# A change to a kernel

A Trainium2 kernel in raw Bass. Each change is traced through the code before it is run; then its result is given, and at the end why.

## The inputs

The reference program's inputs, by name, type and shape:

~~~text
x: float32 [4, 256, 256]
ctx_2048: float32 [4, 256, 256]
pos_BxS2: int32 [4, 256]
itok_BxS_4096_4607: int32 [4, 256]
L0_attn_wq: float32 [256, 256]
L0_attn_wk: float32 [256, 256]
L0_attn_wv: float32 [256, 256]
L0_attn_wo: float32 [256, 256]
L0_attn_fq1_w: float32 [16, 16]
L0_attn_fq1_b: float32 [16]
L0_attn_fq2_w: float32 [16, 16]
L0_attn_fq2_b: float32 [16]
L0_attn_fk1_w: float32 [16, 16]
L0_attn_fk1_b: float32 [16]
L0_attn_fk2_w: float32 [16, 16]
L0_attn_fk2_b: float32 [16]
L0_attn_norm_w: float32 [16]
L0_xattn_Wq: float32 [2048, 256]
L0_xattn_Wk: float32 [512, 256]
L0_xattn_Wv: float32 [512, 256]
L0_xattn_Wo: float32 [256, 2048]
L0_xattn_q_norm_w: float32 [128]
L0_xattn_k_norm_w: float32 [128]
L0_ffn_w_fc: float32 [640, 256]
L0_ffn_w_proj: float32 [256, 640]
L1_attn_in_proj_weight: float32 [1024, 256]
L1_attn_conv1d_weight: float32 [512, 4]
L1_attn_x_proj_weight: float32 [160, 512]
L1_attn_dt_proj_weight: float32 [512, 128]
L1_attn_dt_proj_bias: float32 [512]
L1_attn_A_log: float32 [512, 16]
L1_attn_D: float32 [512]
L1_attn_out_proj_weight: float32 [256, 512]
L1_xattn_Wq: float32 [256, 256]
L1_xattn_Wk: float32 [256, 256]
L1_xattn_Wv: float32 [256, 256]
L1_ffn_W_gate: float32 [16, 256]
L1_ffn_W_qkv: float32 [768, 256]
L2_attn_w_qkv: float32 [768, 256]
L2_attn_b_qkv: float32 [768]
L2_attn_w_out: float32 [256, 256]
L2_attn_b_out: float32 [256]
L2_xattn_Wq: float32 [256, 256]
L2_xattn_bq: float32 [256]
L2_xattn_Wkv: float32 [256, 512]
L2_xattn_bkv: float32 [512]
L2_xattn_Wp: float32 [256, 256]
L2_xattn_bp: float32 [256]
L2_ffn_router_w: float32 [8, 256]
L2_ffn_wg: float32 [8, 256, 256]
L2_ffn_wu: float32 [8, 256, 256]
L2_ffn_wd: float32 [8, 256, 256]
L3_attn_W_rvk: float32 [768, 256]
L3_attn_W_out: float32 [256, 256]
L3_attn_time_decay: float32 [256]
L3_attn_time_first: float32 [256]
L3_xattn_Wi: float32 [768, 16]
L3_xattn_bi: float32 [16]
L3_xattn_Wf: float32 [768, 16]
L3_xattn_bf: float32 [16]
L3_xattn_ln_scale: float32 [256]
L3_ffn_w_gate_up: float32 [2048, 256]
L3_ffn_w_down: float32 [256, 1024]
~~~

## The kernel

This version passes the check below. Parts that the changes do not touch are left out, as marked.

~~~python
from contextlib import ExitStack, contextmanager
import itertools
import numpy as np
import concourse.bass as bass
from concourse import mybir
P = 128
B, S, D = 4, 256, 256
TOK = B * S
NT = TOK // P
F32 = mybir.dt.float32
BF16 = mybir.dt.bfloat16
I32 = mybir.dt.int32
# ... lines 13 to 16 left out
AX = mybir.AxisListType
# ... lines 18 to 35 left out
def few(w, parts=P):
# ... lines 37 to 39 left out
def pack_weights(a):
# ... lines 41 to 61 left out
    L["L1_xattn"] = dict(wq=T("L1_xattn_Wq"), wk=channel_rows(np.ascontiguousarray(kv[:, 0].T)),
                         wv=channel_rows(np.ascontiguousarray(kv[:, 1].T)))
# ... lines 64 to 76 left out
    apart = np.zeros((16, 1), a["L3_xattn_bi"].dtype)
    L["L3_xattn"] = dict(wif=channel_rows(np.concatenate([a["L3_xattn_Wi"], np.zeros_like(a["L3_xattn_Wi"]),
                                                          a["L3_xattn_Wf"]], 1)),
                         bif=few(np.concatenate([a["L3_xattn_bi"].reshape(16, 1), apart,
# ... lines 81 to 84 left out
def shape_constants():
    p, j = np.arange(P)[:, None], np.arange(P)[None, :]
    f = np.float32
    inv_freq = (f(1.0) / np.power(f(10000.0), np.arange(0, P, 2, dtype=f) / f(P))).astype(f)
    return dict(
        ident=(p == j).astype(f),
        keep=(p <= j).astype(f),
        deny_q=np.where(j > p, f(NEG), f(0)),
# ... lines 93 to 98 stand in the diff
    at, n = {}, 0
    for k, v in parts.items():
        at[k] = (n, v.shape[1])
        n += v.shape[1]
    return np.ascontiguousarray(np.concatenate(list(parts.values()), 1).astype(np.float32, copy=False)), at
class Count:
# ... lines 105 to 112 left out
def places(g, ctx):
    def sb(name, shape, dtype=F32):
        g.count += 1
        return ctx.enter_context(g.nc.sbuf_tensor(f"{name}_{g.count}", shape, dtype))
    def pb(name, shape, dtype=F32):
        g.count += 1
        return ctx.enter_context(g.nc.psum_tensor(f"{name}_{g.count}", shape, dtype))
    return sb, pb
# ... lines 121 to 130 left out
def bcast(ap, n):
    return ap.unsqueeze(len(ap.shape)).to_broadcast([*ap.shape, n])
def mid(ap, n):
    return ap.unsqueeze(1).to_broadcast([ap.shape[0], n, *ap.shape[1:]])
# ... lines 135 to 138 left out
        sb, pb = places(g, ctx)
        ps = [pb(f"{name}_ps{i}", [P, 512]) for i in range(NB)]
# ... lines 141 to 183 left out
def put(g, dst, bias=None, scale=None):
    def store(e, ps):
        src = ps
        if len(dst.shape) == 3:
            src = ps.rearrange("p (a b) -> p a b", a=dst.shape[1])
# ... lines 189 to 199 left out
def channel_jobs(g, w, src, kt, m_tiles, store_of, tokens=TOK, m=P):
# ... lines 201 to 214 left out
def transpose_jobs(g, src, dst, tiles=NT, ct=2):
# ... lines 216 to 221 left out
def layer_norm(g, weights=None, out=None):
    nc = g.nc
    Y, X, XT = g.Y, g.X, g.XT
    with ExitStack() as ctx:
        sb, pb = places(g, ctx)
# ... lines 227 to 229 left out
        ps = [pb(f"ln_ps{i}", [P, 4, P]) for i in range(4)]
# ... lines 231 to 295 left out
        sb, pb = places(g, ctx)
# ... lines 297 to 324 left out
def out_residual(g, src, w, kt, bias=None, scale=None):
    nc = g.nc
    with ExitStack() as ctx:
        sb, pb = places(g, ctx)
        ps = [pb(f"res_ps{i}", [P, 256]) for i in range(4)]
        with stage(g, "res_product res_summed res_biased res_stats") as (block, product, summed, biased, stats_made):
            @block.tensor
            def _(pe):
                for i in range(NT):
                    if i >= 4:
                        pe.wait_ge(summed, i - 3)
# ... lines 336 to 354 left out
def L0_attn(g, W):
    nc = g.nc
    with ExitStack() as ctx:
        sb, pb = places(g, ctx)
        q1, kT = sb("q1", [P, 2, TOK]), sb("kT", [P, 2, TOK])
# ... lines 360 to 362 left out
        with ExitStack() as ctx2:
# ... lines 364 to 372 left out
            for w, src, dst, bc in ((W("fq1"), q0, q1, 0), (W("fk1"), k0, k1, 2)):
                for m in range(2):
                    for n in range(2):
                        part = slice(n * 512, n * 512 + 512)
# ... lines 377 to 385 left out
def feature_products(g, W, q0, q1, k0, k1, kT, fb):
    nc = g.nc
    with ExitStack() as ctx:
        sb, pb = places(g, ctx)
        ps = [pb(f"fp_ps{i}", [P, 512]) for i in range(4)]
        with stage(g, "fp_product fp_multiplied") as (block, product, multiplied):
            @block.tensor
            def _(pe):
                for i in range(8):
                    if i >= 4:
                        pe.wait_ge(multiplied, i - 3)
                    src, w = ((q0, W("fq2")), (k0, W("fk2")))[i // 4]
# ... lines 398 to 400 left out
            def _(dve):
                for i in range(8):
                    dve.wait_ge(product, i + 1)
                    a, dst, bc = ((q1, q1, 1), (k1, kT, 3))[i // 4]
                    m, part = i % 4 // 2, slice(i % 2 * 512, i % 2 * 512 + 512)
# ... lines 406 to 410 left out
def gqa(g, W, cos, sin):
# ... lines 412 to 415 left out
    N, U = 16 * B, 16 * B
    SCALE = 128 ** -0.5
    with ExitStack() as ctx:
        sb, pb = places(g, ctx)
        pj, pi = pb("gq_item", [P, 512]), pb("gq_item_t", [P, 4, P])
        sc = [pb(f"gq_s{i}", [P, 512]) for i in range(2)]
        pt = [pb(f"gq_t{i}", [P, 2, 256]) for i in range(2)]
        po, py = pb("gq_o", [P, 256]), pb("gq_y", [P, 2, 256])
# ... lines 424 to 453 left out
        with stage(g, "gq_proj gq_copied gq_weighted gq_sine gq_cosine gq_squared gq_reduced gq_rotated gq_mean "
# ... lines 455 to 461 left out
            def project(n):
# ... lines 463 to 465 left out
                if j < 8:
                    kt = j % 4
                    src, t, w = (g.CT, g.XT)[kt // 2], 2 * b + kt % 2, wk if j < 4 else wv
                else:
                    src, t, w = g.XT, 2 * b + j % 2, wq[:, :, (j - 8) // 2 * 512:(j - 8) // 2 * 512 + 512]
# ... lines 471 to 484 left out
            def scores(c):
                b, u = c // 16, c % 16
                nc.tensor.wait_ge(item_stored, 12 * b + 6 + 2 * (u // 4))
                for t in range(2):
                    if c >= 1:
                        nc.tensor.wait_ge(exped, 2 * (c - 1) + t + 1)
                    nc.tensor.matmul(sc[t][:, :], QT[:, u, t * P:t * P + P], KT[b % 2][:, u // 4, :],
                                     start=True, stop=True).then_inc(scored, 1)
# ... lines 493 to 503 left out
            def outputs(c):
                b, u = c // 16, c % 16
                nc.tensor.wait_ge(evac_v, c + 1)
                nc.tensor.wait_ge(evac_a, c + 1)
                if c >= 1:
                    nc.tensor.wait_ge(stored, c)
                for k in range(4):
                    last = nc.tensor.matmul(po[:, :], V[b % 2][:, k, u // 4 * P:u // 4 * P + P], prT[c % 2][:, k, :],
                                            start=(k == 0), stop=(k == 3))
                last.then_inc(out_ready, 1)
# ... lines 514 to 709 left out
        self.g, self.items, self.groups, self.coef, self.arrived = g, items, groups, coef, arrived
        sb, _ = places(g, ctx)
        n = max(groups) + 1
        self.count, self.ngroups = len(items), n
        self.part = sb("ta_part", [P, len(items)])
# ... lines 715 to 750 left out
        w, _, out = self.items[i]
# ... lines 752 to 761 left out
        sb, pb = places(g, ctx)
        tf = g.ternary.tf.rearrange("p (a b) -> p a b", a=2)
        tp = g.ternary.tp.rearrange("p (a b) -> p a b", a=5)
        sc, sall = g.ternary.scales, sb("ff_all", [P, 1])
        h = sb("ff_h", [P, 5, TOK])
        r = [sb(f"ff_r{i}", [P, 512]) for i in range(3)]
        ps = [pb(f"ff_ps{i}", [P, 512]) for i in range(3)]
        py = [pb(f"ff_y{i}", [P, 512]) for i in range(3)]
# ... lines 770 to 824 left out
        sb, pb = places(g, ctx)
# ... lines 826 to 832 left out
def selective_scan(g, W, delta, dx, xc, rows, bct, zs):
    nc = g.nc
    CT, NS, HT = 4, 16, 512
    U = 2 * NS * CT
    LAG = 4
    with ExitStack() as ctx:
        sb, pb = places(g, ctx)
# ... lines 840 to 947 left out
    G = B * 8
    wq, wk, wv = W("wq", 2), W("wk", 2), W("wv", 2)
    with ExitStack() as ctx:
        sb, pb = places(g, ctx)
        sc = [pb(f"bc_s{i}", [P, 512]) for i in range(4)]
        po = [pb(f"bc_o{i}", [P, S]) for i in range(2)]
# ... lines 954 to 959 left out
        kT, qT = ([sb(f"bc_{n}{i}", [P, 2, 16, P], BF16) for i in range(2)] for n in ("kT", "qT"))
# ... lines 961 to 1037 left out
            def out_turns(i):
                nc.tensor.wait_ge(out_stored, i + 1)
                if i >= 1:
                    nc.tensor.wait_ge(normed, i)
                for t in range(2):
                    last = nc.tensor.transpose(pt[:, t].rearrange("p h d -> p (h d)"), ob[i % 2][:, t * P:t * P + P],
                                               g.ident)
                last.then_inc(out_turned, 1)
# ... lines 1046 to 1130 left out
                def store_out(i):
                    dve.wait_ge(used, i + 1)
                    if i >= 2:
                        dve.wait_ge(out_turned, i - 1)
                    nc.vector.tensor_copy(ob[i % 2][:, :], po[i % 2][:, :]).then_inc(out_stored, 1)
# ... lines 1136 to 1186 left out
    U = B * 16
    wqkv, wg = W("wqkv", 2), W("wg", 2)
    with ExitStack() as ctx:
        sb, pb = places(g, ctx)
        sc = [pb(f"sh_s{i}", [P, 512]) for i in range(3)]
        ptb = [pb(f"sh_t{i}", [P, 512]) for i in range(2)]
        pt = [t[:, 0:384].rearrange("p (a b) -> p a b", a=3) for t in ptb]
        po = [pb(f"sh_o{i}", [P, S]) for i in range(2)]
        pot = pb("sh_ot", [P, 2, 4, 32])
        plg = pot[:].rearrange("p t h d -> p (t h d)")[:, 0:128].rearrange("p (t h) -> p t h", t=NT)
        qT, kT = sb("sh_q", [P, NT, 16, P], BF16), sb("sh_k", [P, NT, P], BF16)
# ... lines 1198 to 1235 left out
            def turn_keys(b):
                nc.tensor.wait_ge(kterms, b + 1)
                if b >= 2:
                    nc.tensor.wait_ge(kstored, b - 1)
                for t in range(2):
                    last = nc.tensor.transpose(po[b % 2][:, 64 * t:64 * t + 64].bitcast(BF16),
                                               kst[:, 2 * b + t].rearrange("p j d -> p (j d)"), g.ident_b)
                last.then_inc(kturned, 1)
# ... lines 1244 to 1281 left out
            def out_turns(i):
                nc.tensor.wait_ge(out_stored, i + 1)
                if i >= 1:
                    nc.tensor.wait_ge(normed, i)
                for t in range(2):
                    last = nc.tensor.transpose(pot[:, t].rearrange("p h d -> p (h d)"), ob[i % 2][:, t * P:t * P + P],
                                               g.ident)
                last.then_inc(out_turned, 1)
# ... lines 1290 to 1333 left out
                def store_keys(b):
                    act.wait_ge(kturned, b + 1)
                    nc.scalar.copy(kT[:, 2 * b:2 * b + 2, :].rearrange("p t n -> p (t n)"),
                                   po[b % 2][:, 0:P].bitcast(BF16)).then_inc(kstored, 1)
# ... lines 1338 to 1431 left out
                def store_out(i):
                    dve.wait_ge(used, i + 1)
                    if i >= 2:
                        dve.wait_ge(out_turned, i - 1)
                    nc.vector.tensor_copy(ob[i % 2][:, :], po[i % 2][:, :]).then_inc(out_stored, 1)
# ... lines 1437 to 1482 left out
        sb, pb = places(g, ctx)
        pj, sc, py = ([pb(f"si_{n}{i}", [P, 512]) for i in range(2)] for n in ("j", "s", "y"))
        pt, po = pb("si_t", [P, 2, S]), pb("si_o", [P, 2, S])
        qT, kT, oT = ([sb(f"si_{n}{i}", [P, 2, S]) for i in range(2)] for n in ("qT", "kT", "oT"))
# ... lines 1487 to 1510 left out
            def scores(b):
                nc.tensor.wait_ge(queries, 2 * b + 2)
                nc.tensor.wait_ge(keys, 2 * b + 2)
                if b >= 2:
                    nc.tensor.wait_ge(exped, 2 * b - 2)
                for t in range(2):
                    for k in range(2):
                        last = nc.tensor.matmul(sc[b % 2][:, t * S:t * S + S], qT[b % 2][:, k, t * P:t * P + P],
                                                kT[b % 2][:, k, :], start=(k == 0), stop=(k == 1))
                last.then_inc(scored, 1)
# ... lines 1521 to 1528 left out
            def outputs(b):
                nc.tensor.wait_ge(copied, b + 1)
                nc.tensor.wait_ge(values, b + 1)
                if b >= 1:
                    nc.tensor.wait_ge(stored, 2 * b)
                for c in range(2):
                    for k in range(2):
                        last = nc.tensor.matmul(po[:, c, :], v[b % 3][:, k, c * P:c * P + P], prT[b % 2][:, k, :],
                                                start=(k == 0), stop=(k == 1))
                last.then_inc(out_ready, 1)
# ... lines 1539 to 1621 left out
                def finish(b):
                    for t in range(2 * b, 2 * b + 2):
                        fin.add(t)
                    for t in range(2 * b, 2 * b + 2):
                        fin.observe(t)
# ... lines 1627 to 1646 left out
        sb, pb = places(g, ctx)
        qT, kT = sb("qT", [P, NT, 8, P], BF16), sb("kT", [P, NT, 8, P], BF16)
# ... lines 1649 to 1655 left out
    U = NT * 16
# ... lines 1657 to 1661 left out
        sb, pb = places(g, ctx)
        sc = [pb(f"qc_s{i}", [P, TOK]) for i in range(3)]
        po = [pb(f"qc_o{i}", [P, 256]) for i in range(2)]
# ... lines 1665 to 1692 left out
            def scores(u):
                t, h = u // 16, u % 16
                e = slice(64 * (h % 2), 64 * (h % 2) + 64)
                if u >= 3:
                    nc.tensor.wait_ge(exped, u - 2)
                for n in range(2):
                    last = nc.tensor.matmul(sc[u % 3][:, n * 512:n * 512 + 512], qT[e, t, h // 2, :],
                                            kT[e, 4 * n:4 * n + 4, h // 2, :], start=True, stop=True)
                last.then_inc(scored, 1)
            def outputs(u):
                t, h = u // 16, u % 16
                nc.tensor.wait_ge(turned[u % R], 16 * (u // R + 1))
                if h == 0 and t >= 2:
                    nc.tensor.wait_ge(normed, t - 1)
                for k in range(NT):
                    last = nc.tensor.matmul(po[t % 2][:, 16 * h:16 * h + 16], prT[u % R][:, k, :].bitcast(F16),
                                            vi[:, h // 8, k, 16 * (h % 8):16 * (h % 8) + 16], start=(k == 0), stop=(k == NT - 1))
                last.then_inc(used, 1)
# ... lines 1711 to 1801 left out
def experts_ahead(g, W, ctx, arrived):
    E = 8
    sb, _ = places(g, ctx)
    g.wgu, g.wd = sb("wgu", [P, E, 2, 512], BF16), sb("wd", [P, E, 2, 256], BF16)
    items = []
    for n, dst in (("wg", lambda e: g.wgu[:, e, :, 0:256]), ("wu", lambda e: g.wgu[:, e, :, 256:512]),
                   ("wd", lambda e: g.wd[:, e, :, :])):
# ... lines 1809 to 1812 left out
def L2_ffn(g, W, weights):
    nc = g.nc
    E = 8
    wgu, wd, sc, router = g.wgu, g.wd, g.ahead.scales, W("router", 2)
    with ExitStack() as ctx:
        sb, pb = places(g, ctx)
        inv, r, mx = sb("x_inv", [P, NT]), sb("x_r", [P, NT]), sb("x_mx", [P, NT])
        mask, prod, fac = sb("x_mask", [P, NT, E]), sb("x_prod", [P, 3, NT, E]), sb("x_fac", [P, 3, NT])
# ... lines 1821 to 1828 left out
        pgu, pt, py, px = ([pb(f"x_{n}{i}", [P, 512]) for i in range(2)] for n in ("pgu", "pt", "py", "px"))
# ... lines 1830 to 1927 left out
                def keep(i):
                    n, e = spreads[i]
                    act.wait_ge(spread, i + 1)
                    nc.scalar.copy(mb[:, e, n * 512:n * 512 + 512], buffer(i)[:, :]).then_inc(kept_act, 1)
# ... lines 1932 to 1996 left out
                def keep(i):
                    n, e = spreads[i]
                    dve.wait_ge(spread, i + 1)
                    nc.vector.tensor_copy(mb[:, e, n * 512:n * 512 + 512], buffer(i)[:, :]).then_inc(kept_dve, 1)
# ... lines 2001 to 2066 left out
def L3_attn(g, W, weights):
    nc = g.nc
    rvk, wout, td, tf = W("rvk", 2), W("wout", 2), W("td"), W("tf")
    HT = 512
    units = [(hf, m) for hf in range(2) for m in range(2)]
    with ExitStack() as ctx:
        sb, pb = places(g, ctx)
        kp = [pb(f"dm_k{i}", [P, HT]) for i in range(2)]
        vp = [pb(f"dm_vr{i}", [P, HT]) for i in range(4)]
        ps = [pb(f"dm_out{i}", [P, 256]) for i in range(2)]
# ... lines 2077 to 2082 left out
        before = lambda x, u: x[:, u, :, 0:S]
# ... lines 2084 to 2246 left out
def L3_xattn(g, W, weights):
    nc = g.nc
    U, G = B * 16, B * 4
    wif, bias, ln = W("wif", 6), W("bif"), W("ln")
    ahead = g.ahead
    with ExitStack() as ctx:
        sb, pb = places(g, ctx)
        sc = [pb(f"mc_s{i}", [P, 512]) for i in range(3)]
        pm = [pb(f"mc_m{i}", [P, 512]) for i in range(2)]
        po = [pb(f"mc_o{i}", [P, S]) for i in range(2)]
        pot = pb("mc_ot", [P, 2, 4, 32])
# ... lines 2258 to 2260 left out
        qm = [g.gap[:, 0:4096].rearrange("p (j c s) -> p j c s", j=8, c=2), sb("mc_qm", [P, 8, 2, S])]
        w = [g.gap[:, 4096 + 384 * i:4480 + 384 * i].rearrange("p (a b) -> p a b", a=3) for i in range(8)]
        E = [sb(f"mc_e{i}", [P, 384]) for i in range(3)]
# ... lines 2264 to 2266 left out
        parts = sb("mc_parts", [P, TOK], BF16)
        at, floor = sb("mc_at", [P, NT, 16]), sb("mc_floor", [P, NT, 16])
# ... lines 2269 to 2350 left out
            def out_turns(i):
                nc.tensor.wait_ge(out_stored, i + 1)
                if i >= 1:
                    nc.tensor.wait_ge(done, i)
                for t in range(2):
                    last = nc.tensor.transpose(pot[:, t].rearrange("p h d -> p (h d)"), ob[i % 2][:, t * P:t * P + P],
                                               g.ident)
                last.then_inc(out_turned, 1)
# ... lines 2359 to 2422 left out
                def store_out(i):
                    act.wait_ge(used, i + 1)
                    if i >= 2:
                        act.wait_ge(out_turned, i - 1)
                    nc.scalar.copy(ob[i % 2][:, :], po[i % 2][:, :]).then_inc(out_stored, 1)
# ... lines 2428 to 2580 left out
    sb, _ = places(g, ctx)
# ... lines 2582 to 2584 left out
    for group, (w, dst) in enumerate(((W("gu"), flat(g.wgu)), (W("dn"), flat(g.wdn)))):
# ... lines 2586 to 2590 left out
def L3_ffn(g, W, weights, result):
    nc = g.nc
    FF = 1024
    with ExitStack() as ctx:
        sb, pb = places(g, ctx)
        wgu, wdn, sc = g.wgu, g.wdn, g.ahead.scales
# ... lines 2597 to 2607 left out
        py = [pb(f"f3_y{i}", [P, 256]) for i in range(2)]
        with stage(g, "f3_cin f3_x_scaled f3_x_made f3_x_turned f3_x_stored f3_product f3_silu f3_h f3_chain f3_rounded f3_q "
# ... lines 2610 to 2614 left out
            def _(pe):
# ... lines 2616 to 2643 left out
                def down(t):
                    pe.wait_ge(hT_ready, t + 1)
                    if t >= 2:
                        pe.wait_ge(fin.summed, t - 1)
# ... lines 2648 to 2692 left out
            def _(dve):
# ... lines 2694 to 2707 left out
                def add(t):
                    dve.wait_ge(y_ready, t + 1)
                    nc.vector.scalar_tensor_tensor(g.Y[:, t, :], py[t % 2][:, :], out[:, t:t + 1], g.X[:, t, :],
                                                   ALU.mult, ALU.add).then_inc(fin.summed, 1)
# ... lines 2712 to 2749 left out
class RopeAhead:
# ... lines 2751 to 2757 left out
        sb, _ = places(g, ctx)
# ... lines 2759 to 2765 left out
    def scratch(self, ctx):
        sb, _ = places(self.g, ctx)
        self.pf = sb("rope_pf", [P, 16])
        self.f, self.n = (sb(f"rope_{x}", [P, 16, 64]) for x in "fn")
    def find_angles(self, link, angles):
# ... lines 2771 to 2774 left out
        link(nc.vector.tensor_tensor(f[:], bcast(pf[:, :], 64), mid(self.g.inv_freq, 16), ALU.mult))
# ... lines 2776 to 2790 left out
        nc.vector.tensor_scalar(c[:], c[:], -1.0, np.pi / 2, ALU.mult, ALU.add).then_inc(angles, 1)
    def take_sines(self, angles, sines):
        nc = self.g.nc
        nc.scalar.wait_ge(angles, 1)
        nc.scalar.activation(self.cos[:], self.cos[:], ACT.Sin).then_inc(sines, 1)
        nc.scalar.activation(self.sin[:], self.sin[:], ACT.Sin).then_inc(sines, 1)
class LanesAhead:
    CHUNKS = 8
    def __init__(self, g, ctx, n):
# ... lines 2800 to 2824 stand in the diff
        nc.tensor.transpose(self.ps[0:1, 0:32], self.part[:, :], self.g.ident[0:32, 0:32]).then_inc(turned, 1)
    def add_lanes(self, turned, chain, total):
        nc, row = self.g.nc, self.row
        link = Count(nc.vector, chain)
        nc.vector.wait_ge(turned, 1)
        link(nc.vector.tensor_copy(row[:].rearrange("p a b -> p (a b)"), self.ps[0:1, 0:32]))
        for m in (8, 4, 2):
            link(nc.vector.tensor_tensor(row[:, :, 0:m], row[:, :, 0:m], row[:, :, m:2 * m], ALU.add))
        nc.vector.tensor_tensor(row[:, :, 0:1], row[:, :, 0:1], row[:, :, 1:2], ALU.add).then_inc(total, 1)
    def spread(self, total, turned):
        nc = self.g.nc
        nc.tensor.wait_ge(total, 1)
        nc.tensor.matmul(self.ps[:, 32:34], self.g.ones[0:1, :], self.row[:, :, 0], start=True, stop=True).then_inc(turned, 1)
    def keep(self, turned, total):
        nc = self.g.nc
        nc.vector.wait_ge(turned, 2)
        nc.vector.tensor_copy(self.sums[:, :], self.ps[:, 32:34]).then_inc(total, 1)
        nc.vector.wait_ge(total, 2)
class FirstTernary:
    PIECES = 4
    def __init__(self, g, W, ctx, gap, arrived):
        self.g, self.arrived = g, arrived
        sb, _ = places(g, ctx)
# ... lines 2848 to 2861 left out
    def compare(self, k, limits, made, lower):
        nc = self.g.nc
        i, w, _ = self.piece(k)
        if k == 0:
            nc.gpsimd.wait_ge(limits, 2)
            nc.gpsimd.wait_ge(self.g.weights_in, self.arrived)
# ... lines 2868 to 2876 left out
class RowsAhead:
    NEACH = 2
    def __init__(self, g, ctx):
        self.g = g
        sb, _ = places(g, ctx)
# ... lines 2882 to 2888 left out
    def read(self, c):
        nc, g = self.g.nc, self.g
        hf, n0 = c // (self.chunks // 2), c % (self.chunks // 2) * self.NEACH
        src = g.b_dram[n0:n0 + self.NEACH, hf * 512:hf * 512 + 512].unsqueeze(0).to_broadcast([P, self.NEACH, 512])
        nc.sync.dma_start(self.rows[c % 2][:], src).then_inc((g.rows_even, g.rows_odd)[c % 2], 16)
def turned_out(g, y, w):
    nc = g.nc
    with ExitStack() as ctx:
        sb, pb = places(g, ctx)
        ps = [pb(f"to_ps{i}", [P, 256]) for i in range(2)]
        pt = [pb(f"to_pt{i}", [P, 4, P]) for i in range(2)]
        yt = [sb(f"to_yt{i}", [P, 4, P]) for i in range(2)]
        with stage(g, "to_turned to_stored to_product to_summed to_stats") as (
                block, turned, stored, product, summed, stats_made):
            @block.tensor
            def _(pe):
                for i in range(NT + 1):
# ... lines 2906 to 2911 left out
                    if i >= 1:
                        t = i - 1
                        pe.wait_ge(stored, t + 1)
                        if t >= 2:
                            pe.wait_ge(summed, t - 1)
# ... lines 2917 to 2928 left out
            def _(dve):
                for t in range(NT + 1):
                    if t < NT:
                        dve.wait_ge(product, t + 1)
                        nc.vector.scalar_tensor_tensor(g.Y[:, t, :], ps[t % 2][:, :], 1.0, g.X[:, t, :], ALU.mult,
                                                       ALU.add).then_inc(summed, 1)
                    if t >= 1:
                        dve.wait_ge(summed, t)
                        tile_stats(g, t - 1).then_inc(stats_made, 1)
                dve.wait_ge(stats_made, NT)
def scan_inputs(g, W, xc, zs, delta, dx, bct, rows):
    nc = g.nc
    win, xp, dtw, cw, dtb = W("win", 2), W("xp", 4), W("dt"), W("cw", 4), W("dtb")
    CT, HT = 4, 512
    with ExitStack() as ctx:
        sb, pb = places(g, ctx)
# ... lines 2945 to 2948 left out
        part = lambda hf: slice(hf * HT, hf * HT + HT)
        batches = lambda t, hf, m: t[:, m, part(hf)].rearrange("p (b t) -> p b t", b=2)
        FEW = 2 + CT + CT
        with stage(g, "si_xproduct si_tap si_conv si_silu si_zproduct si_zstored si_mproduct si_mstored si_dx") as (
# ... lines 2953 to 3009 left out
            def _(act):
# ... lines 3011 to 3014 left out
                def silu(hf, m):
                    i = CT * hf + m
                    act.wait_ge(conv, 3 * i + 3)
                    nc.scalar.activation(xc[:, m, part(hf)], xc[:, m, part(hf)], ACT.Silu).then_inc(silud, 1)
# ... lines 3019 to 3021 left out
                def arrived(j):
                    act.wait_ge(mproduct, j + 1)
                    return mps[j % 3]
                def store_rank(hf):
                    nc.scalar.copy(low[:, part(hf)], arrived(FEW * hf)[:, :]).then_inc(mstored, 1)
                    nc.scalar.copy(bc[:, part(hf)], arrived(FEW * hf + 1)[0:32, :]).then_inc(mstored, 1)
                def store_steps(hf):
                    for t in range(CT):
                        nc.scalar.copy(bct[:, CT * hf + t, :], arrived(FEW * hf + 2 + t)[:, 0:32]).then_inc(mstored, 1)
# ... lines 3031 to 3080 left out
class Finish:
    NAMES = "fi_product fi_summed fi_stats fi_var fi_std fi_chain fi_x fi_turned fi_stored"
    def __init__(self, g, ctx, sems, ps, pt, before=None, scale=1.0):
        self.g, self.ps, self.pt, self.scale = g, ps, pt, scale
        self.before = g.X if before is None else before
        (self.product, self.summed, self.stats, self.var, self.std, self.chain, self.x, self.turned, self.stored) = sems
        sb, _ = places(g, ctx)
# ... lines 3088 to 3128 left out
    def turn(self, half):
        nc, g = self.g.nc, self.g
        nc.tensor.wait_ge(self.x, 4 * half + 4)
        for c in range(2):
            if half == 1:
                nc.tensor.wait_ge(self.stored, c + 1)
            for j in range(4):
                last = nc.tensor.transpose(self.pt[c][:, j * P:j * P + P], g.X[:, 4 * half + j, c * P:c * P + P], g.ident)
            last.then_inc(self.turned, 1)
# ... lines 3138 to 3142 left out
def quantized_inputs(g, W, qT, kT, vi, sq, wp, ahead):
    nc = g.nc
    PAIRS = NT // 2
# ... lines 3146 to 3148 left out
    with ExitStack() as ctx:
        sb, pb = places(g, ctx)
# ... lines 3151 to 3161 left out
        with stage(g, "qi_bias qi_product qi_stored qi_turned qi_rounded qi_zeroed qi_kscaled qi_first qi_rest qi_second "
# ... lines 3163 to 3170 left out
            def _(pe):
                def channels(j):
# ... lines 3173 to 3175 left out
                    w, src = {"k": (wkv, g.CT), "q": (wq, g.XT), "v": (wkv[:, :, 256:512], g.CT)}[kind]
# ... lines 3177 to 3180 left out
                def turn(i):
                    src, p = (kc, i) if i < PAIRS else (qc, i - PAIRS)
                    pe.wait_ge(stored, 4 * (i // PAIRS) + 2 * (p // 2) + 2)
                    if i >= 3:
                        pe.wait_ge(rounded, i - 2)
                    for t in range(2):
                        for m in range(2):
                            at = (2 * p + t) * P
                            last = nc.tensor.transpose(tps[i % 3][:, t, m * P:m * P + P], src[:, m, at:at + P], g.ident)
                    last.then_inc(turned, 1)
# ... lines 3191 to 3204 left out
            def _(act):
# ... lines 3206 to 3220 left out
                def sum_weights(first, last):
                    for i in range(first, last):
                        if i >= 1:
                            act.wait_ge(ahead_sum, i)
                        nc.scalar.activation(ahead.low[0][:], ahead.items[i][0], ACT.Abs,
                                             accum_out=ahead.part[:, i:i + 1]).then_inc(ahead_sum, 1)
# ... lines 3227 to 3242 left out
                act.wait_ge(g.weights_in, ahead.arrived)
# ... lines 3244 to 3254 left out
            def _(pool):
# ... lines 3256 to 3271 left out
                nc.gpsimd.tensor_tensor(g.X[:], g.X[:], mid(bp, NT), ALU.add).then_inc(x_biased, 1)
# ... lines 3273 to 3282 left out
            def _(dve):
# ... lines 3284 to 3329 left out
                dve.wait_ge(g.weights_in, ahead.arrived)
                nc.vector.tensor_reduce(ahead.part[:, SPLIT:], ahead.rest, AX.X, ALU.add,
                                        apply_absolute_value=True).then_inc(ahead_reduced, 1)
                ahead.thresholds(pa, ahead_total, link)
            @block.sync
            def _(sp):
                def turn_keys(p):
                    sp.wait_ge(k_made, p + 1)
                    for t in range(2):
                        sp.dma_start(kT[:, 2 * p + t], ks[p][:, 16 * t:16 * t + 16].rearrange("p h j d -> p (h j d)"),
                                     transpose=True).then_inc(landed[p], 16)
# ... lines 3341 to 3346 left out
                for p in range(PAIRS):
                    turn_keys(p)
                for p in range(PAIRS):
                    turn_queries(p)
                for m in range(2):
                    sp.wait_ge(v_made, m + 1)
                    sp.dma_start(vi[:, m], vb[:, m, :], transpose=True).then_inc(v_out, 16)
                for p in range(PAIRS):
                    sp.wait_ge(landed[p], 64)
# ... lines 3356 to 3379 stand in the diff
            @block.gpsimd
# ... lines 3381 to 3393 stand in the diff
                for c in range(2):
                    last = nc.tensor.transpose(pst[:, c, :], kT[:, c, b * S:b * S + P], g.ident)
                last.then_inc(keys_turned, 1)
            def sum_keys(b):
                nc.tensor.wait_ge(keys_stored, b + 1)
# ... lines 3399 to 3434 stand in the diff
                if i >= 1:
                    nc.tensor.wait_ge(done, i)
                for t in range(2):
                    last = nc.tensor.transpose(pot[:, t].rearrange("p h d -> p (h d)"), ob[i % 2][:, t * P:t * P + P],
                                               g.ident)
                last.then_inc(out_turned, 1)
# ... lines 3441 to 3463 stand in the diff
                    act.wait_ge(keys_turned, b + 1)
                    if b >= 1:
                        act.wait_ge(summed, b)
                    nc.scalar.copy(kd[:], pst[:, 0:2, :]).then_inc(keys_stored, 1)
                def store_out(i):
                    act.wait_ge(used, i + 1)
                    if i >= 2:
# ... lines 3471 to 3515 stand in the diff
    with ExitStack() as ctx:
        sb, pb = places(g, ctx)
        g.X, g.Y, g.XT, g.CT = sb("X", [P, NT, D]), sb("Y", [P, NT, D]), sb("XT", [P, 2, TOK]), sb("CT", [P, 2, TOK])
        g.stats = sb("stats", [P, NT, 6])
        g.consts = sb("consts", [P, sum(n for _, n in const_at.values())])
        width = max(spans[i][1] + spans[i + 1][1] for i in range(len(spans) - 1))
        region = sb("weights", [P, width])
        g.wbuf = [region[:, 0:n] if i % 2 == 0 else region[:, width - n:width] for i, (_, n) in enumerate(spans)]
        const = lambda n: g.consts[:, const_at[n][0]:const_at[n][0] + const_at[n][1]]
        g.ident = const("ident")
        g.keep = const("keep")
        g.deny_q = const("deny_q")
# ... lines 3528 to 3533 stand in the diff
        keep3 = sb("keep3", [P, 3, P])
        g.keep3 = keep3[:, :, :]
        ident_b = sb("ident_b", [P, P], BF16)
        g.ident_b = ident_b[:, :]
        deny_b, deny_kb, third_b = sb("deny_b", [P, P], BF16), sb("deny_kb", [P, P], BF16), sb("third_b", [P, 32], BF16)
# ... lines 3539 to 3545 left out
        g.b_dram = nc.dram_tensor("b_rows", (16, TOK), F32, kind="Internal").ap()
        def weights_of(i):
            def W(name, k=None):
                n0, n = parts[i][name]
# ... lines 3550 to 3555 left out
        g.lanes = LanesAhead(g, ahead, 640 * D // 16)
# ... lines 3557 to 3560 left out
        with stage(g, "keep_made") as (block, keep_made):
            @block.vector
            def _(dve):
                nc.vector.tensor_copy(keep3[:, 0, :], g.keep).then_inc(keep_made, 1)
                nc.vector.tensor_copy(keep3[:, 1, :], g.ones).then_inc(keep_made, 1)
                nc.vector.tensor_copy(keep3[:, 2, :], g.keep).then_inc(keep_made, 1)
# ... lines 3567 to 3575 left out
        for i in range(first, last + 1):
# ... lines 3577 to 3582 left out
            arrived = 16 * got if i < last else None
# ... lines 3584 to 3603 left out
def layouts(inputs):
    a = {k: np.asarray(v) for k, v in inputs.items()}
    packed = pack_weights(a)
    blocks, spans, parts, n0 = [], [], [], 0
    for name in LAYERS:
        w, at = pack(packed[name])
# ... lines 3610 to 3617 left out
    arrays = dict(x=tm(a["x"]), xT=cm(a["x"]), ctx=tm(a["ctx_2048"]), ctxT=cm(a["ctx_2048"]),
                  pos=pt(a["pos_BxS2"]), itok=pt(a["itok_BxS_4096_4607"]), consts=consts,
                  lanes=np.ascontiguousarray(np.concatenate(
# ... lines 3621 to 3623 left out
def kernel(**inputs):
    import concourse.bacc as bacc
    from concourse.bass_utils import run_bass_kernel_spmd
    arrays, parts, spans, const_at = layouts(inputs)
# ... lines 3628 to 3635 left out
~~~

## The check

Each version is built for the chip and then run in the instruction-level simulator with its race detector on. The run must end, and the outputs must be finite and agree with the reference within bounds. A version can fail by a data race, a semaphore race, a deadlock, NaN or inf, wrong values, a read of memory that it has not written, or a refusal by the build. The simulator fills memory that was never written with NaN and refuses most reads of bytes that still belong to an earlier tile.

## Change 1, to the kernel above

~~~diff
--- before.py
+++ after.py
@@ -93,6 +93,7 @@
         deny_k=np.where(p > j, f(-NEG), f(0)),
         third=((p % 32 == np.arange(32)[None, :]) & (p < 96)).astype(f),
         eighth=(p // 16 == np.arange(8)[None, :]).astype(f),
+        parity=(p // 16 % 2 == np.arange(2)[None, :]).astype(f),
         inv_freq=rows(inv_freq), ones=np.ones((P, P), f),
         rank=rows(np.arange(16, 0, -1).astype(f)))
 def pack(parts):
@@ -2800,25 +2801,26 @@
         self.g, self.n = g, n // self.CHUNKS
         sb, _ = places(g, ctx)
         self.sums = sb("lane_sums", [P, 2])
-    def scratch(self, ctx):
-        sb, pb = places(self.g, ctx)
-        self.w = [sb(f"lane_w{i}", [32, 1 + self.n]) for i in range(2)]
+    def scratch(self, ctx, ps):
+        sb, _ = places(self.g, ctx)
+        self.w = [sb(f"lane_w{i}", [32, self.n]) for i in range(2)]
+        self.parts = sb("lane_parts", [32, self.CHUNKS])
         self.part, self.row = sb("lane_part", [32, 1]), sb("lane_row", [1, 2, 16])
-        self.ps = pb("lane_ps", [P, 64])
+        self.ps = ps
     def fetch(self, arrived, summed):
         nc, n = self.g.nc, self.n
         for k in range(self.CHUNKS):
             if k >= 2:
-                nc.sync.wait_ge(summed, k)
-            nc.sync.dma_start(self.w[k % 2][:, 1:1 + n], self.g.a["lanes"][:, k * n:k * n + n]).then_inc(arrived[k % 2], 16)
+                nc.sync.wait_ge(summed, k - 1)
+            nc.sync.dma_start(self.w[k % 2][:, :], self.g.a["lanes"][:, k * n:k * n + n]).then_inc(arrived[k % 2], 16)
     def sum_chunk(self, k, arrived, summed):
+        nc, w = self.g.nc, self.w[k % 2]
+        nc.scalar.wait_ge(arrived[k % 2], 16 * (k // 2 + 1))
+        nc.scalar.activation(w[:, :], w[:, :], ACT.Abs, accum_out=self.parts[:, k:k + 1]).then_inc(summed, 1)
+    def sum_columns(self, summed):
         nc = self.g.nc
-        if k == 0:
-            nc.vector.memset(self.w[0][:, 0:1], 0.0).then_inc(summed, 1)
-        nc.vector.wait_ge(arrived[k % 2], 16 * (k // 2 + 1))
-        nc.vector.wait_ge(summed, k + 1)
-        to = self.part[:, :] if k == self.CHUNKS - 1 else self.w[(k + 1) % 2][:, 0:1]
-        nc.vector.tensor_reduce(to, self.w[k % 2][:, :], AX.X, ALU.add, apply_absolute_value=True).then_inc(summed, 1)
+        nc.vector.wait_ge(summed, self.CHUNKS)
+        nc.vector.tensor_reduce(self.part[:, :], self.parts[:, :], AX.X, ALU.add).then_inc(summed, 1)
     def turn(self, summed, turned):
         nc = self.g.nc
         nc.tensor.wait_ge(summed, self.CHUNKS + 1)
@@ -3356,24 +3358,26 @@
                 sp.wait_ge(v_out, 32)
 def chunked_core(g, q, kT, v, o, lanes):
     nc = g.nc
-    U = B * 16
-    G = U // 4
+    G = B * 4
     with ExitStack() as ctx:
         sb, pb = places(g, ctx)
-        sc = [pb(f"cc_s{i}", [P, 2, P]) for i in range(3)]
+        sc = pb("cc_s", [P, 4, 2, 2, P])
         po = [pb(f"cc_o{i}", [P, S]) for i in range(2)]
         pot, pst = pb("cc_ot", [P, 2, 4, 32]), pb("cc_st", [P, 4, P])
-        qm = [sb(f"cc_qm{i}", [P, 8, 2, S]) for i in range(2)]
-        w = [sb(f"cc_w{i}", [P, 2, P]) for i in range(8)]
+        qm = [sb(f"cc_qm{i}", [P, 2, 2, S]) for i in range(2)]
+        w = [sb(f"cc_w{i}", [P, 4, 2, P]) for i in range(2)]
         ob = [sb(f"cc_ob{i}", [P, S]) for i in range(2)]
         kd = sb("cc_kd", [P, 2, P])
-        state = [sb(f"cc_state{i}", [P, 2, 8, 32]) for i in range(2)]
-        lanes.scratch(ctx)
+        state = [sb(f"cc_state{i}", [P, 2, 2, 4, 32]) for i in range(2)]
+        lanes.scratch(ctx, pst[:, 0, 0:64])
+        lane_chunk = {i: k for k, i in enumerate((1, 3, 5, 6, 8, 10, 11, 13))}
         with stage(g, "cc_zeroed cc_blank cc_q_masked cc_keys_turned cc_keys_stored cc_summed cc_state cc_scored cc_weighted "
                       "cc_used cc_out_stored cc_out_turned cc_done cc_lane_even cc_lane_odd cc_lane_summed cc_lane_turned "
                       "cc_lane_chain cc_lane_total") as (
                 block, zeroed, blank, q_masked, keys_turned, keys_stored, summed, stated, scored, weighted,
                 used, out_stored, out_turned, done, lane_even, lane_odd, lane_summed, lane_turned, lane_chain, lane_total):
+            def group(i):
+                return i // 4, i % 4 // 2, i % 2
             @block.sync
             def _(sp):
                 lanes.fetch((lane_even, lane_odd), lane_summed)
@@ -3381,13 +3385,13 @@
             def _(pool):
                 for b in range(B):
                     if b >= 2:
-                        pool.wait_ge(scored, 16 * (b - 1))
-                    for j in range(8):
-                        nc.gpsimd.tensor_scalar(qm[b % 2][:, j], q[:, :, b * S:b * S + S], g.eighth[:, j:j + 1], 0.25,
+                        pool.wait_ge(scored, 4 * (b - 1))
+                    for r in range(2):
+                        nc.gpsimd.tensor_scalar(qm[b % 2][:, r], q[:, :, b * S:b * S + S], g.parity[:, r:r + 1], 0.25,
                                                 ALU.mult, ALU.mult).then_inc(q_masked, 1)
                     if b == 0:
                         for x in state:
-                            nc.gpsimd.memset(x[:, :, :, 16:32], 0.0).then_inc(blank, 1)
+                            nc.gpsimd.memset(x[:, :, :, :, 16:32], 0.0).then_inc(blank, 1)
             def turn_keys(b):
                 if b >= 1:
                     nc.tensor.wait_ge(stated, 2 * b)
@@ -3399,36 +3403,36 @@
                 for c in range(2):
                     last = nc.tensor.matmul(pst[:, 2 + c, :], kd[:, c, :], v[:, 2 * b, 8 * c:8 * c + 8, :], start=True, stop=True)
                 last.then_inc(summed, 1)
-            def scores(u):
-                b, h = u // 16, u % 16
-                if u >= 3:
-                    nc.tensor.wait_ge(weighted, u - 2)
-                if h < 8:
-                    nc.tensor.wait_ge(q_masked, 8 * b + h + 1)
-                c = h // 8
+            def scores(i):
+                b, c, r = group(i)
+                nc.tensor.wait_ge(q_masked, 2 * b + r + 1)
+                if i >= 2:
+                    nc.tensor.wait_ge(weighted, i - 1)
                 for t in range(2):
                     t0 = b * S + t * P
-                    last = nc.tensor.matmul(sc[u % 3][:, t, :], kT[:, c, t0:t0 + P], qm[b % 2][:, h % 8, c, t * P:t * P + P],
-                                            start=True, stop=True)
+                    for j in range(4):
+                        e = slice(32 * j, 32 * j + 32)
+                        last = nc.tensor.matmul(sc[:, j, i % 2, t, :], kT[e, c, t0:t0 + P],
+                                                qm[b % 2][e, r, c, t * P:t * P + P], start=True, stop=True)
                 last.then_inc(scored, 1)
             def outputs(i):
-                b, c = i // 4, i % 4
-                nc.tensor.wait_ge(weighted, 4 * i + 4)
+                b, c, r = group(i)
+                nc.tensor.wait_ge(weighted, i + 1)
                 if i == 0:
                     nc.tensor.wait_ge(zeroed, 2)
                     nc.tensor.wait_ge(blank, 2)
-                if c == 0:
+                if i % 4 == 0:
                     nc.tensor.wait_ge(stated, 2 * b + 2)
                 if i >= 2:
                     nc.tensor.wait_ge(out_stored, i - 1)
-                for h in range(4):
-                    nc.tensor.matmul(po[i % 2][32 * h:32 * h + 16, 0:P], v[:, 2 * b, 4 * c + h, :], w[(4 * i + h) % 8][:, 0, :],
+                for j in range(4):
+                    nc.tensor.matmul(po[i % 2][32 * j:32 * j + 16, 0:P], v[:, 2 * b, 8 * c + 2 * j + r, :], w[i % 2][:, j, 0, :],
                                      start=True, stop=True)
-                nc.tensor.matmul(po[i % 2][:, P:S], state[b % 2][:, c // 2, 4 * (c % 2):4 * (c % 2) + 4, :],
-                                 q[:, c // 2, b * S + P:b * S + S], start=True, stop=False)
-                for h in range(4):
-                    last = nc.tensor.matmul(po[i % 2][32 * h:32 * h + 16, P:S], v[:, 2 * b + 1, 4 * c + h, :],
-                                            w[(4 * i + h) % 8][:, 1, :], start=False, stop=True)
+                nc.tensor.matmul(po[i % 2][:, P:S], state[b % 2][:, c, r].rearrange("p j d -> p (j d)"),
+                                 q[:, c, b * S + P:b * S + S], start=True, stop=False)
+                for j in range(4):
+                    last = nc.tensor.matmul(po[i % 2][32 * j:32 * j + 16, P:S], v[:, 2 * b + 1, 8 * c + 2 * j + r, :],
+                                            w[i % 2][:, j, 1, :], start=False, stop=True)
                 last.then_inc(used, 1)
             def out_turns(i):
                 nc.tensor.wait_ge(out_stored, i + 1)
@@ -3441,23 +3445,22 @@
             @block.tensor
             def _(pe):
                 turn_keys(0)
-                for i in range(U + 6):
-                    if i == 56:
-                        lanes.turn(lane_summed, lane_turned)
-                    if i == 62:
-                        lanes.spread(lane_total, lane_turned)
-                    if i < U:
+                for i in range(G + 2):
+                    if i < G:
                         scores(i)
-                    if i == 1:
+                    if i == 0:
                         sum_keys(0)
-                    if i % 16 == 8 and i + 16 < U:
-                        turn_keys(i // 16 + 1)
-                    if i % 16 == 11 and i + 16 < U:
-                        sum_keys(i // 16 + 1)
-                    if i >= 2 and (i - 2) % 4 == 3 and i - 2 < U:
-                        outputs((i - 2) // 4)
-                    if i >= 4 and (i - 4) % 4 == 3 and i - 4 < U:
-                        out_turns((i - 4) // 4)
+                    if i % 4 == 2 and i + 4 < G:
+                        turn_keys(i // 4 + 1)
+                    if i % 4 == 3 and i + 4 < G + 3 and i < G - 1:
+                        sum_keys(i // 4 + 1)
+                    if 1 <= i <= G:
+                        outputs(i - 1)
+                    if i >= 2:
+                        out_turns(i - 2)
+                pe.wait_ge(stated, 2 * B)
+                lanes.turn(lane_summed, lane_turned)
+                lanes.spread(lane_total, lane_turned)
             @block.scalar
             def _(act):
                 def store_keys(b):
@@ -3471,45 +3474,45 @@
                         act.wait_ge(out_turned, i - 1)
                     nc.scalar.copy(ob[i % 2][:, :], po[i % 2][:, :]).then_inc(out_stored, 1)
                 store_keys(0)
-                for u in range(U + 3):
-                    if u % 16 == 9 and u + 16 < U:
-                        store_keys(u // 16 + 1)
-                    if u >= 3 and (u - 3) % 4 == 3 and u - 3 < U:
-                        store_out((u - 3) // 4)
+                for i in range(G + 1):
+                    if i >= 1:
+                        store_out(i - 1)
+                    if i % 4 == 2 and i + 4 < G:
+                        store_keys(i // 4 + 1)
+                    if i in lane_chunk:
+                        lanes.sum_chunk(lane_chunk[i], (lane_even, lane_odd), lane_summed)
             def finish(i):
-                b, c = i // 4, i % 4
+                b, c, r = group(i)
                 nc.vector.wait_ge(out_turned, i + 1)
-                nc.vector.tensor_copy(o[:, 2 * b:2 * b + 2, 4 * c:4 * c + 4, :], pot[:, :, :, 0:16]).then_inc(done, 1)
+                nc.vector.tensor_copy(o[:, 2 * b:2 * b + 2, 8 * c + r:8 * c + 8:2, :], pot[:, :, :, 0:16]).then_inc(done, 1)
             def store_state(b):
                 nc.vector.wait_ge(summed, b + 1)
                 if b >= 2:
                     nc.vector.wait_ge(used, 4 * (b - 1))
                 for c in range(2):
-                    nc.vector.scalar_tensor_tensor(state[b % 2][:, c, :, 0:16], pst[:, 2 + c, :].rearrange("p (h d) -> p h d", h=8),
-                                                   0.25, bcast(g.eighth, 16), ALU.mult, ALU.mult).then_inc(stated, 1)
+                    dst = state[b % 2][:, c].rearrange("p r j d -> p j r d")[:, :, :, 0:16]
+                    src = pst[:, 2 + c, :].rearrange("p (j r d) -> p j r d", j=4, r=2)
+                    mask = bcast(g.eighth.rearrange("p (j r) -> p j r", j=4), 16)
+                    nc.vector.scalar_tensor_tensor(dst, src, 0.25, mask, ALU.mult, ALU.mult).then_inc(stated, 1)
             @block.vector
             def _(dve):
                 for i in range(2):
                     nc.vector.memset(po[i][:, :], 0.0).then_inc(zeroed, 1)
-                for u in range(U + 6):
-                    if u < U:
-                        dve.wait_ge(scored, u + 1)
-                        if u >= 8 and u % 4 == 0:
-                            dve.wait_ge(used, u // 4 - 1)
-                        nc.vector.tensor_tensor(w[u % 8][:], sc[u % 3][:], g.keep3[:, 0:3:2, :], ALU.mult).then_inc(weighted, 1)
-                    if u == 2:
+                for i in range(G + 2):
+                    if i < G:
+                        dve.wait_ge(scored, i + 1)
+                        if i >= 2:
+                            dve.wait_ge(used, i - 1)
+                        nc.vector.tensor_tensor(w[i % 2][:], sc[:, :, i % 2], mid(g.keep3[:, 0:3:2, :], 4), ALU.mult).then_inc(weighted, 1)
+                    if i == 0:
                         store_state(0)
-                    if u % 16 == 13 and u + 16 < U:
-                        store_state(u // 16 + 1)
-                    if u >= 6 and (u - 6) % 4 == 3 and u - 6 < U:
-                        finish((u - 6) // 4)
-                    if u % 6 == 5 and u // 6 < lanes.CHUNKS:
-                        lanes.sum_chunk(u // 6, (lane_even, lane_odd), lane_summed)
-                    if u == 58:
-                        lanes.add_lanes(lane_turned, lane_chain, lane_total)
-                    if u == 65:
-                        lanes.keep(lane_turned, lane_total)
-                dve.wait_ge(done, G)
+                    if i % 4 == 3 and i < G - 1:
+                        store_state(i // 4 + 1)
+                    if i >= 2:
+                        finish(i - 2)
+                lanes.sum_columns(lane_summed)
+                lanes.add_lanes(lane_turned, lane_chain, lane_total)
+                lanes.keep(lane_turned, lane_total)
 def program(nc, a, out, parts, spans, const_at, first=0, last=11):
     g = Core()
     g.nc = nc
@@ -3528,6 +3531,7 @@
         g.deny_k = const("deny_k")
         g.third = const("third")
         g.eighth = const("eighth")
+        g.parity = const("parity")
         g.inv_freq = const("inv_freq")
         g.ones = const("ones")
         g.rank = const("rank")
~~~

### Trace

1. The hunks in order.
 - Constants: `parity` is added, [P, 2].
 - `LanesAhead.scratch`: takes a PSUM view, drops `lane_ps`, adds `parts` [32, 8], and `w` loses its first column.
 - `fetch`: waits for `summed` k - 1. `sum_chunk` moves to ScalarE with `accum_out`, and `sum_columns` is new on VectorE.
 - `chunked_core` buffers: `sc` becomes one [P, 4, 2, 2, P] tensor, `qm` two parities, `w` two buffers of four heads, `state` [P, 2, 2, 4, 32].
 - GpSimd: two masks per batch and a 5-D memset slice.
 - TensorE: `scores`, `outputs` and the loop run per group of four heads.
 - ScalarE: new loop with the lane chunks.
 - VectorE: `finish`, `store_state` and the loop change; the lane tail moves to the end and `wait_ge(done, G)` goes.
 - `program`: `g.parity`.

2. Constants. `p // 16 % 2` against [0, 1] gives [128, 2], and `pack` records width 2 under "parity". `const("parity")` reads it. A 32-row slice `e` of `kT` holds heads 8c+2j and 8c+2j+1, and `qm[..., r]` zeroes the wrong one. The head computed is 8c+2j+r, which agrees with `v[:, 2 * b, 8 * c + 2 * j + r, :]` and with `o[..., 8 * c + r:8 * c + 8:2, :]` (four heads). Values are consistent.

3. Lanes. Chunk k refills `w[k % 2]`, last read by chunk k-2, whose completion makes `lane_summed` k-1. For k=2 the wait is 1; for k=7 it is 6. Both match. The eight keys 1, 3, 5, 6, 8, 10, 11, 13 give chunks 0 to 7, and every `parts` column is written before `nc.vector.wait_ge(summed, self.CHUNKS)`. The reduction makes 9, which `turn` awaits as CHUNKS + 1. No other increment can fill that count.

4. Lane PSUM. `pst[:, 0, 0:64]` shares a bank with the key sums. `pe.wait_ge(stated, 2 * B)` waits for 8, the two increments of each of four `store_state` calls. The last reads of `pst` are then complete. Afterwards the copy of columns 0:32 precedes `total` 1, and `spread` waits for it. That closes the reuse.

5. GpSimd. Batch b rewrites `qm[b % 2]` after `scored` 4(b-1): for b=2 that is 4, all groups of batch 0. Group i=0 waits for `q_masked` 1, i=1 for 2, i=15 for 8. Correct. The memset slice has free dims 2, 2, 4, 16, whose first three have strides 256, 128, 32 and fold into 16 by 32. It is regular; whether the builder folds it is not printed.

6. Key and state order. `turn_keys` runs at i = 2, 6, 10 for batches 1, 2, 3; `sum_keys` at 3, 7, 11; `store_keys` at 2, 6, 10; `store_state` at 3, 7, 11.
 Is there a cycle at i=2? ScalarE runs `store_out(1)` first and needs `used` 2. TensorE does `scores(2)`, `turn_keys(1)` with `stated` 2 already possible from VectorE's i=0, then `outputs(1)` with `weighted` 2. No cycle.
 At i=3 `sum_keys(1)` needs `keys_stored` 2, given by ScalarE after `store_out(1)`. VectorE then passes `summed` 2 and sets `stated` to 4, which `outputs(4)` awaits at TensorE's i=5.
 At the end, `out_turns(15)` at i=17 needs `done` 15, which is `finish(14)` at VectorE's i=16. `finish(15)` follows. No deadlock.

7. `w` and `po`. The VectorE write of `w[i % 2]` waits for `used` i-1, so group i-2 has been consumed. `outputs(i)` waits for `out_stored` i-1, so `po[i % 2]` is free. At i=2 both waits are 1. State for batch 2 waits for `used` 4. These close. `state[b % 2][:, c, r]` flattens to 128 contiguous columns, with head j at output partitions 32j, as in the old packing.

8. `sc` and banks. One partition takes 4 × 2 × 2 × 128 × 4 = 8192 bytes, four banks. One j takes 2 × 2 × 128 × 4 = 2048 bytes, a whole bank. With two `po`, `pot` and `pst` on a bank each, the total is 8 banks.
 Does the new row tiling collide with itself? Four matmuls take rows 32j and write `sc[:, j, i % 2, t, :]`, so each row tile has its own bank. That part closes.
 The slot index `i % 2` stands inside j, however: slot 0 is bytes 0 to 1023 of every bank and slot 1 is bytes 1024 to 2047 of the same banks.

9. Can TensorE write one slot while VectorE reads the other? The writer's guard is
 `if i >= 2: nc.tensor.wait_ge(weighted, i - 1)`.
 The reader is `dve.wait_ge(scored, i + 1)` followed by the `tensor_tensor` on `sc[:, :, i % 2]`, which increments `weighted`.
 Trip i=0: `scores(0)` writes slot 0 of banks 0 to 3 and `scored` becomes 1. VectorE starts reading slot 0 of all four banks, 1024 elements per partition.
 Trip i=1: TensorE passes `sum_keys(0)`, which waits only for `keys_stored` 1, then `q_masked` 2. `scores(1)` has no wait on `weighted`. Nothing orders it against VectorE's read for group 0.
 Middle trip i=7: the wait is `weighted` 6, satisfied when group 5 has been read. VectorE may be reading group 6 in slot 0 while TensorE writes slot 1.
 Last trip i=15: the wait is 14, while the read for group 14 is unordered.
 Byte ranges are disjoint, yet bank and all four quadrants are common: matmuls with M=128 write partitions 0 to 127, and the read covers 128 partitions. The Trainium skill's PSUM page says that two different engines on one bank and quadrant collide even at disjoint columns, and that guarding is by bank, not by address.

10. Does another wait indirectly close it? `q_masked` comes from GpSimd, which waits for `scored` only. Before `scores(i)`, TensorE ran `outputs(i - 2)`, needing `weighted` i-1 again, and `out_turns(i - 3)`, needing `done` i-3. For i=4, 8, 12 the preceding `sum_keys` needs `keys_stored`, produced on ScalarE after `store_out` of an older group. None requires `weighted` i. The gap stays open in every trip. The removed code used three separate `cc_s` tensors and reused a slot three units later, so its read and write could lie in different banks.

11. Remaining operands. `mid(g.keep3[:, 0:3:2, :], 4)` gives [P, 4, 2, P], matching `sc[:, :, i % 2]` and `w`. Only one input is in PSUM. `store_state` uses [P, 4, 2, 16] for `dst`, `src` and `mask`, again with one PSUM tensor. The removed `done` wait leaves `finish(15)` ahead of the lane operations on the same queue, which end in `wait_ge(total, 2)`; VectorE is strict FIFO. No prior fault appears there.

12. Weighing. Head mapping, semaphore counts and slot reuse by bytes are sound. The fault is the double buffer folded into each bank: from `scores(1)` against the read of group 0, TensorE writes and VectorE reads banks 0 to 3 with nothing between them. The read is long and the eight matmuls come soon after, so overlap is expected at once. The 4-free-dim memset is a lesser build doubt. The forecast is a PSUM bank conflict.

Verdict before the run: it fails with a data race (chance of passing: 17 in 100).

### Result

The version was refused by the build.

~~~text
AssertionError: scalar_tensor_tensor: out lowers to [[512, 128], [32, 4], [128, 2], [1, 16]], which has 3 free dimensions of more than one element; the compiler back end takes at most two besides the partition dimension (contiguous dimensions merge: slice or rearrange the operand so that they do, or issue one scalar_tensor_tensor per outer index) (the compiler back end: "ScalarTensorTensor instruction requires 2D or 3D inputs")
  line 382, in L0_attn: chunked_core(g, q1, kT, heads(v), heads(o), g.lanes)
  line 3497, in chunked_core: @block.vector
  line 3508, in _: store_state(0)
  line 3496, in store_state: nc.vector.scalar_tensor_tensor(dst, src, 0.25, mask, ALU.mult, ALU.mult).then_inc(stated, 1)
~~~

## Trying a fix

The message refuses the `scalar_tensor_tensor` in `store_state`. Its output `dst` takes 16 of the 32 columns of every (j, r) pair, in the order j, r, d: [32, 4], [128, 2], [1, 16]. The j step is 32, the r step 128, and in the order j, r they do not merge, so three free dimensions stay where two are allowed. The change's split of `state` by parity, with the `dst` line, set this off. A repair needs one instruction per r, giving [32, 4], [1, 16] for `dst`, [32, 4], [1, 16] for the source and [2, 4], [0, 16] for the mask. `stated` then rises by four per batch, so its three waits must double. Step 9 also found the open bank conflict on `sc`; `scores(i)` must wait for `weighted` i.

~~~diff
--- before.py
+++ after.py
@@ -3395,5 +3395,5 @@
             def turn_keys(b):
                 if b >= 1:
-                    nc.tensor.wait_ge(stated, 2 * b)
+                    nc.tensor.wait_ge(stated, 4 * b)
                 for c in range(2):
                     last = nc.tensor.transpose(pst[:, c, :], kT[:, c, b * S:b * S + P], g.ident)
@@ -3407,6 +3407,6 @@
                 b, c, r = group(i)
                 nc.tensor.wait_ge(q_masked, 2 * b + r + 1)
-                if i >= 2:
-                    nc.tensor.wait_ge(weighted, i - 1)
+                if i >= 1:
+                    nc.tensor.wait_ge(weighted, i)
                 for t in range(2):
                     t0 = b * S + t * P
@@ -3423,5 +3423,5 @@
                     nc.tensor.wait_ge(blank, 2)
                 if i % 4 == 0:
-                    nc.tensor.wait_ge(stated, 2 * b + 2)
+                    nc.tensor.wait_ge(stated, 4 * b + 4)
                 if i >= 2:
                     nc.tensor.wait_ge(out_stored, i - 1)
@@ -3459,5 +3459,5 @@
                     if i >= 2:
                         out_turns(i - 2)
-                pe.wait_ge(stated, 2 * B)
+                pe.wait_ge(stated, 4 * B)
                 lanes.turn(lane_summed, lane_turned)
                 lanes.spread(lane_total, lane_turned)
@@ -3491,8 +3491,9 @@
                     nc.vector.wait_ge(used, 4 * (b - 1))
                 for c in range(2):
-                    dst = state[b % 2][:, c].rearrange("p r j d -> p j r d")[:, :, :, 0:16]
                     src = pst[:, 2 + c, :].rearrange("p (j r d) -> p j r d", j=4, r=2)
-                    mask = bcast(g.eighth.rearrange("p (j r) -> p j r", j=4), 16)
-                    nc.vector.scalar_tensor_tensor(dst, src, 0.25, mask, ALU.mult, ALU.mult).then_inc(stated, 1)
+                    mask = g.eighth.rearrange("p (j r) -> p j r", j=4)
+                    for r in range(2):
+                        nc.vector.scalar_tensor_tensor(state[b % 2][:, c, r, :, 0:16], src[:, :, r, :], 0.25,
+                                                       bcast(mask[:, :, r], 16), ALU.mult, ALU.mult).then_inc(stated, 1)
             @block.vector
             def _(dve):
~~~

Each `scalar_tensor_tensor` now has two free dimensions, and the three waits on `stated` match 4, 8, 12 and 16 increments. `scores(i)` starts only after the read of group i - 1; that read needs `used` i - 2, from `outputs(i - 3)`, so no cycle arises. The build stopped before `finish`, whose `tensor_copy` output has three free dimensions, and before the lane tail. The dropped wait for `done` is another doubt. Passing is the likelier outcome. Chance of passing: 72 in 100.

The patched version gave wrong values.

~~~text
output 0 (4, 256, 256): relative error 9.048e-02 (under 2e-2 is asked for); farthest at (1, 70, 99): -0.9433836936950684 for 3.3966782093048096
~~~

### A second try, on top of the first

The first refusal is gone, and no race or deadlock is reported; wrong values now show. The output is off by 9.048e-02 overall, farthest at (1, 70, 99). Recounting heads 8c + 2j + r, masks, `state` and `stated` finds no mapping slip, and a wrong head would likely cost more. What remains global is the lane total, which likely sets the first ternary layer's limits. The change replaced one running sum, carried in column 0 of `w`, by eight `accum_out` sums added afterwards, so fp32 rounding differs. A weight near a limit can then change class, and later discrete choices can enlarge that. A repair has to restore the old order of addition; the likely fault is in those lines. The regrouping and the shared `pst` stay, and the wait for `done` returns.

~~~diff
--- before.py
+++ after.py
@@ -2804,6 +2804,5 @@
     def scratch(self, ctx, ps):
         sb, _ = places(self.g, ctx)
-        self.w = [sb(f"lane_w{i}", [32, self.n]) for i in range(2)]
-        self.parts = sb("lane_parts", [32, self.CHUNKS])
+        self.w = [sb(f"lane_w{i}", [32, 1 + self.n]) for i in range(2)]
         self.part, self.row = sb("lane_part", [32, 1]), sb("lane_row", [1, 2, 16])
         self.ps = ps
@@ -2812,14 +2811,14 @@
         for k in range(self.CHUNKS):
             if k >= 2:
-                nc.sync.wait_ge(summed, k - 1)
-            nc.sync.dma_start(self.w[k % 2][:, :], self.g.a["lanes"][:, k * n:k * n + n]).then_inc(arrived[k % 2], 16)
+                nc.sync.wait_ge(summed, k)
+            nc.sync.dma_start(self.w[k % 2][:, 1:1 + n], self.g.a["lanes"][:, k * n:k * n + n]).then_inc(arrived[k % 2], 16)
     def sum_chunk(self, k, arrived, summed):
-        nc, w = self.g.nc, self.w[k % 2]
-        nc.scalar.wait_ge(arrived[k % 2], 16 * (k // 2 + 1))
-        nc.scalar.activation(w[:, :], w[:, :], ACT.Abs, accum_out=self.parts[:, k:k + 1]).then_inc(summed, 1)
-    def sum_columns(self, summed):
         nc = self.g.nc
-        nc.vector.wait_ge(summed, self.CHUNKS)
-        nc.vector.tensor_reduce(self.part[:, :], self.parts[:, :], AX.X, ALU.add).then_inc(summed, 1)
+        if k == 0:
+            nc.vector.memset(self.w[0][:, 0:1], 0.0).then_inc(summed, 1)
+        nc.vector.wait_ge(arrived[k % 2], 16 * (k // 2 + 1))
+        nc.vector.wait_ge(summed, k + 1)
+        to = self.part[:, :] if k == self.CHUNKS - 1 else self.w[(k + 1) % 2][:, 0:1]
+        nc.vector.tensor_reduce(to, self.w[k % 2][:, :], AX.X, ALU.add, apply_absolute_value=True).then_inc(summed, 1)
     def turn(self, summed, turned):
         nc = self.g.nc
@@ -3480,6 +3479,4 @@
                     if i % 4 == 2 and i + 4 < G:
                         store_keys(i // 4 + 1)
-                    if i in lane_chunk:
-                        lanes.sum_chunk(lane_chunk[i], (lane_even, lane_odd), lane_summed)
             def finish(i):
                 b, c, r = group(i)
@@ -3512,7 +3509,9 @@
                     if i >= 2:
                         finish(i - 2)
-                lanes.sum_columns(lane_summed)
+                    if i in lane_chunk:
+                        lanes.sum_chunk(lane_chunk[i], (lane_even, lane_odd), lane_summed)
                 lanes.add_lanes(lane_turned, lane_chain, lane_total)
                 lanes.keep(lane_turned, lane_total)
+                dve.wait_ge(done, G)
 def program(nc, a, out, parts, spans, const_at, first=0, last=11):
     g = Core()
~~~

The lane sum again adds the same numbers in the old order. Its count runs 1 for the memset and 9 after chunk 7, which `turn` awaits; fetch k waits for k, so chunk k - 2 has been read. VectorE waits there only for DMAs and its own increments, so no cycle arises. The diagnosis rests on exclusion: a mapping error may have been missed. That weighs heavily. Chance of passing: 42 in 100.

The patched version passed the check.

The last run confirms the check passes, but not why. That fp32 rounding moved a weight across a limit is a guess at left-out lines. The first try's split cures the refusal, but its text was too strict in saying that a repair needs one instruction per `r`: the message also allows another slice or arrangement of the operand, and one instruction per `j` would leave two free dimensions as well. Given up are the ScalarE lane sum and the overlap of `scores(i)` with the read of group i - 1. The patched version was not run on a chip.

## Why change 1 failed

The deciding rule comes from the message: a `scalar_tensor_tensor` operand may keep at most two free dimensions of more than one element once contiguous ones are merged. Before the change, `state[b % 2][:, c, :, 0:16]` kept the heads in one run of eight with one step, so the cut to 16 columns left two.

The second run showed wrong values behind the refusal. The last run bears out that the lane sum on ScalarE had a part in them. By what mechanism, the runs do not show.

On a chip. The build refuses this version, so no program exists and nothing reaches a chip.

The trace in hindsight. Step 11 went wrong. It wrote "`store_state` uses [P, 4, 2, 16] for `dst`, `src` and `mask`" and checked only that the shapes agree and that one tensor is in PSUM. Equal shapes do not make legal operands: the strides of `dst` were never worked out.

Step 12 placed its build doubt on the memset, whose outer three free dimensions fold into one, as step 5 had worked out. The build refused another instruction. The verdict forecast a data race, and the refusal came before any race could be tested.

Steps 8 to 10 named a second fault, the two slots of `sc` sharing banks 0 to 3 with only `weighted` i - 1 awaited. The PSUM page supports it by its bank × quadrant rule, but no version that had it reached the simulator. In the patched version `nc.tensor.wait_ge(weighted, i)` orders each group's writes after the previous read.

Step 3 checked the counts and slots of the lane chunks, and step 11 let the wait for `done` go. Neither asked whether the new order of addition keeps the lane total the same to the last bit. The wrong values of the second run went away once the lane sum was put back, so that place, at least, deserved a doubt in step 12.

To carry over. When a change splits, slices or permutes dimensions in an operand of `scalar_tensor_tensor`, write out its [step, count] pairs, merge the contiguous ones, and count the free dimensions of more than one element that are left against the two that the back end takes. A refusal by the build tests no values, so keep every other doubt open until a run has tested it.
